# A change to a kernel

A Trainium2 kernel in Tile for eight cores. Each change is traced through the code before it is run; then its result is given, and at the end why.

## The inputs

From the reference program:

~~~python
kernel_name = 'mk_perceiver_d1_seqx_r4_216559'
~~~

The reference program's inputs, by name, type and shape, before any split over the cores:

~~~text
x: bfloat16 [1, 256, 512]
ctx_512: bfloat16 [1, 4096, 128]
L0_xattn_Wq: bfloat16 [2048, 512]
L0_xattn_w_kc_q: bfloat16 [16, 128, 384]
L0_xattn_w_kc_kv: bfloat16 [16, 128, 128]
L0_xattn_W_qr: bfloat16 [16, 384, 64]
L0_xattn_W_kr: bfloat16 [16, 128, 64]
L0_xattn_Wo: bfloat16 [512, 2048]
L0_attn_ln_w: bfloat16 [512]
L0_attn_ln_b: bfloat16 [512]
L0_attn_W_in: bfloat16 [512, 1536]
L0_attn_W_out: bfloat16 [512, 512]
L0_ffn_w1: bfloat16 [1408, 512]
L0_ffn_w2: bfloat16 [512, 1408]
L0_ffn_w3: bfloat16 [1408, 512]
~~~

## The kernel

This version passes the check below.

~~~python
from contextlib import ExitStack
import numpy as np
import ml_dtypes
from concourse import mybir
import concourse.bass as bass
from concourse.mybir import AluOpType as A, ActivationFunctionType as AF, AxisListType as AX, EngineType as ET
BF = mybir.dt.bfloat16
F32 = mybir.dt.float32
G8 = [list(range(8))]
ALLAX = ("core_a", "core_b", "hbm")
MAGIC = 12582912.0
EPS = 1e-5
SYNC = mybir.DependencyInfo(mybir.DependencyClass.Sync, mybir.DependencyReason.DATA)
def input_shard_spec():
    return {
        "ctx_512": (None, ALLAX, None),
        "L0_xattn_Wq": (ALLAX, None),
        "L0_xattn_w_kc_q": (ALLAX, None, None),
        "L0_xattn_w_kc_kv": (ALLAX, None, None),
        "L0_xattn_W_qr": (ALLAX, None, None),
        "L0_xattn_W_kr": (ALLAX, None, None),
        "L0_xattn_Wo": (None, ALLAX),
        "L0_ffn_w1": (ALLAX, None),
        "L0_ffn_w3": (ALLAX, None),
        "L0_ffn_w2": (None, ALLAX),
    }
def _tables():
    bf = ml_dtypes.bfloat16
    dim = 384
    inv = 1.0 / 10000.0 ** (np.arange(0, dim, 2, dtype=np.float64) / dim)
    inv = np.repeat(inv, 2)
    tok = np.array([2 * p + qt for qt in range(2) for p in range(128)], dtype=np.float64)
    ang = inv[:, None] * tok[None, :]
    cos, sin = np.cos(ang), np.sin(ang)
    sinp = np.concatenate([sin[192:], -sin[:192]], axis=0)
    qtab = np.stack([cos, sinp], axis=1).reshape(3, 128, 2, 256).transpose(1, 0, 2, 3)
    qtab = np.ascontiguousarray(qtab).reshape(128, 3 * 2 * 256).astype(bf)
    dim = 128
    inv = 1.0 / 10000.0 ** (np.arange(0, dim, 2, dtype=np.float64) / dim)
    inv = np.repeat(inv, 2)
    pos = np.arange(4096, dtype=np.float64)
    ang = pos[:, None] * inv[None, :]
    cos, sin = np.cos(ang), np.sin(ang)
    sins = np.concatenate([-sin[:, :64], sin[:, 64:]], axis=1)
    kvtab = np.stack([cos.reshape(8, 128, 4, 128), sins.reshape(8, 128, 4, 128)], axis=2)
    kvtab = np.ascontiguousarray(kvtab).reshape(8, 128, 1024).astype(bf)
    inv = 1.0 / 10000.0 ** (np.arange(0, 16, 2, dtype=np.float64) / 16)
    pos = np.arange(256, dtype=np.float64)
    ang = np.repeat(pos[:, None] * inv[None, :], 2, axis=1)
    C = np.ones((256, 2, 4, 32))
    C[..., :16] = np.cos(ang)[:, None, None, :]
    S = np.zeros((256, 2, 4, 16))
    sg = np.sin(ang) * np.tile([-1.0, 1.0], 8)[None, :]
    S[:] = sg[:, None, None, :]
    sc = 1.0 / np.sqrt(32.0)
    C[:, 0] *= sc
    S[:, 0] *= sc
    tab = np.concatenate([C.reshape(256, 256), S.reshape(256, 128)], axis=1)
    rtab = np.zeros((8, 128, 384), np.float32)
    for r in range(8):
        for g in range(4):
            rtab[r, 32 * g:32 * g + 32] = tab[32 * r:32 * r + 32]
    return qtab, kvtab, rtab.astype(np.float32)
def _consts():
    bf = ml_dtypes.bfloat16
    ident = np.eye(128, dtype=np.float32)
    sel = np.zeros((128, 2, 4, 32), np.float32)
    for r in range(8):
        for a in range(16):
            for qt in range(2):
                sel[16 * r + a, qt, :, 2 * a + qt] = 1.0
    i32 = np.tile(np.eye(32, dtype=np.float32), (4, 4))
    bones = np.kron(np.eye(4, dtype=np.float32), np.ones((32, 32), np.float32))
    return np.concatenate([ident, sel.reshape(128, 256), i32, bones], axis=1).astype(bf)
def kernel(tc, ins, outs):
    nc = tc.nc
    V, S, P, T = nc.vector, nc.scalar, nc.gpsimd, nc.tensor
    qtab_h, kvtab_h, rtab_h = _tables()
    cst_h = _consts()
    d_qtab = nc.inline_tensor(qtab_h, name="qtab")
    d_kvtab = nc.inline_tensor(kvtab_h, name="kvtab")
    d_rtab = nc.inline_tensor(rtab_h, name="rtab")
    d_cst = nc.inline_tensor(cst_h, name="cstb")
    x = ins["x"]
    ctx = ins["ctx_512"]
    Wq = ins["L0_xattn_Wq"]
    wkcq = ins["L0_xattn_w_kc_q"]
    wkckv = ins["L0_xattn_w_kc_kv"]
    Wqr = ins["L0_xattn_W_qr"]
    Wkr = ins["L0_xattn_W_kr"]
    Wo = ins["L0_xattn_Wo"]
    Win = ins["L0_attn_W_in"]
    Wout = ins["L0_attn_W_out"]
    lnw = ins["L0_attn_ln_w"]
    lnb = ins["L0_attn_ln_b"]
    w1, w2, w3 = ins["L0_ffn_w1"], ins["L0_ffn_w2"], ins["L0_ffn_w3"]
    out = outs[0]
    def mm(o, l, r, start=True, stop=True):
        return T.matmul(o, lhsT=l, rhs=r, start=start, stop=stop)
    with ExitStack() as stack, tc.sbuf_pool(name="sb", bufs=1) as sb, tc.sbuf_pool(name="wk", bufs=1) as wk, tc.manual_schedule():
        xt = sb.tile([128, 2, 512], BF, name="xt")
        kv = sb.tile([128, 4, 128], BF, name="kv")
        kvt = sb.tile([128, 2, 4, 128], BF, name="kvt")
        cst = sb.tile([128, 640], BF, name="cst")
        wqn = sb.tile([128, 2, 512], BF, name="wqn")
        wkr = sb.tile([128, 2, 64], BF, name="wkr")
        wkcq_t = sb.tile([128, 2, 384], BF, name="wkcq_t")
        qtab = sb.tile([128, 3, 2, 256], BF, name="qtab")
        wqr = sb.tile([128, 3, 2, 64], BF, name="wqr")
        wkv_t = sb.tile([128, 2, 128], BF, name="wkv_t")
        wo_t = sb.tile([128, 4, 256], BF, name="wo_t")
        xr4 = sb.tile([128, 512], BF, name="xr4")
        rtab = sb.tile([128, 384], F32, name="rtab")
        win = sb.tile([128, 4, 1536], BF, name="win")
        wout = sb.tile([128, 4, 512], BF, name="wout")
        lr = sb.tile([128, 2, 4], BF, name="lr")
        w1n = sb.tile([88, 2, 512], BF, name="w1n")
        w3n = sb.tile([88, 2, 512], BF, name="w3n")
        w2n = sb.tile([128, 4, 176], BF, name="w2n")
        late = {}
        nc.sync.dma_start(out=xt[:], in_=x[0].rearrange("(p i) d -> p i d", i=2))
        pid = nc.sync.partition_id()
        S.dma_start(out=kv[:], in_=ctx[0].rearrange("(p j) d -> p j d", j=4))
        S.dma_start(out=cst[:, 0:128], in_=d_cst[:, 0:128])
        nc.sync.dma_start(out=kvt[:].rearrange("p s j d -> p s (j d)"), in_=d_kvtab[bass.ds(pid, 1), :, :].rearrange("o p (s f) -> p (o s) f", s=2))
        nc.sync.dma_start(out=wqn[:], in_=Wq.rearrange("(h k) d -> k h d", h=2))
        nc.sync.dma_start(out=wkr[:], in_=Wkr.rearrange("h d r -> d h r"))
        for h in range(2):
            nc.sync.dma_start(out=wqr[:, :, h, :], in_=Wqr[h].rearrange("(c p) r -> p c r", p=128))
        nc.sync.dma_start(out=wkcq_t[:], in_=wkcq.rearrange("h k q -> k h q"))
        nc.sync.dma_start(out=qtab[:], in_=d_qtab[:, :].rearrange("p (c s f) -> p c s f", c=3, s=2))
        nc.sync.dma_start(out=w1n[:], in_=w1.rearrange("(i p) d -> p i d", p=88))
        nc.sync.dma_start(out=w3n[:], in_=w3.rearrange("(i p) d -> p i d", p=88))
        nc.sync.dma_start(out=w2n[:], in_=w2.rearrange("(j p) c -> p j c", p=128))
        ident = cst[:, 0:128]
        sel4 = cst[:, 128:384].rearrange("p (q c t) -> p q (c t)", q=2, c=4)
        i32x4 = cst[:, 384:512]
        bones = cst[:, 512:640]
        c512 = sb.tile([128, 1], BF, name="c512")
        V.memset(c512[:], 1.0 / 512.0)
        wmf = sb.tile([128, 2], F32, name="wmf")
        wmb = sb.tile([128, 2], BF, name="wmb")
        warm = sb.tile([128, 512], BF, name="warm")
        V.memset(warm[:], 0.0)
        onef = sb.tile([128, 128], F32, name="onef")
        V.memset(onef[:], 1.0)
        mhalf = sb.tile([128, 2], F32, name="mhalf")
        V.memset(mhalf[:], -0.5)
        magc = sb.tile([128, 2], F32, name="magc")
        V.memset(magc[:, 0:1], MAGIC)
        V.memset(magc[:, 1:2], -MAGIC)
        wst = sb.tile([128, 4], F32, name="wst")
        V.memset(wst[:], 0.0)
        kvr = sb.tile([128, 4, 130], BF, name="kvr")
        V.memset(kvr[:, :, 128:130], 1.0)
        par = sb.tile([128, 2, 514], BF, name="par")
        P4 = sb.tile([128, 128], F32, name="P4")
        kvTa = sb.tile([128, 256], BF, name="kvTa")
        kvTb = sb.tile([128, 256], BF, name="kvTb")
        KV = [sb.tile([128, 8, 260], BF, name=f"KV{i}") for i in range(2)]
        KT = [sb.tile([128, 8, 256], BF, name=f"KT{i}") for i in range(2)]
        xc = sb.tile([128, 2, 512], BF, name="xc")
        hT = sb.tile([128, 4, 2, 128], BF, name="hT")
        wqT = sb.tile([128, 4, 2, 128], BF, name="wqT")
        qkT = sb.tile([128, 2, 256], BF, name="qkT")
        W2 = sb.tile([128, 3, 2, 64], BF, name="W2")
        wkrT = sb.tile([128, 128], BF, name="wkrT")
        qT = sb.tile([128, 2, 256], BF, name="qT")
        RS = sb.tile([128, 256], F32, name="RS")
        D2 = sb.tile([128, 2, 128], F32, name="D2")
        qr = sb.tile([128, 256], BF, name="qr")
        M = sb.tile([128, 2, 512], BF, name="M")
        Mm = sb.tile([128, 2], BF, name="Mm")
        Q1 = sb.tile([128, 8, 4, 176], BF, name="Q1")
        Q3 = sb.tile([128, 8, 4, 176], BF, name="Q3")
        Q2 = sb.tile([128, 11, 512], BF, name="Q2")
        sn1 = sb.tile([128, 704], BF, name="sn1")
        sn3 = sb.tile([128, 704], BF, name="sn3")
        sA = sb.tile([128, 512], BF, name="sA")
        sB = sb.tile([48, 512], BF, name="sB")
        swb = sb.tile([128, 3], F32, name="swb")
        wp = sb.tile([128, 4, 1536], BF, name="wp")
        wop = sb.tile([128, 4, 512], BF, name="wop")
        wom = sb.tile([128, 4], BF, name="wom")
        bwr = sb.tile([128, 384], F32, name="bwr")
        lwT = sb.tile([128, 8], F32, name="lwT")
        brep = sb.tile([128, 4, 32], BF, name="brep")
        xcL = sb.tile([128, 128], F32, name="xcL")
        xcN = sb.tile([32, 512], BF, name="xcN")
        mux = sb.tile([128, 2], F32, name="mux")
        ctxN = sb.tile([128, 4, 128], BF, name="ctxN")
        ctxT = sb.tile([128, 4, 128], BF, name="ctxT")
        rden = sb.tile([128, 2, 2], F32, name="rden")
        recv = sb.tile([128, 2, 514], BF, name="recv")
        wsr = sb.tile([128, 8, 4], F32, name="wsr")
        KTR = sb.tile([128, 8, 128], BF, name="KTR")
        VR = sb.tile([128, 8, 128], BF, name="VR")
        fr = sb.tile([32, 8, 512], BF, name="fr")
        cc = stack.enter_context(tc.collective(
            replica_groups=G8, sems=17,
            shared_outs=[KT[0][:], KT[1][:], KV[0][:], KV[1][:], wsr[:], Q1[:], Q3[:], recv[:], KTR[:], VR[:], Q2[:], fr[:]]))
        incs = {}
        def send(k, dst, src, **kw):
            incs[k] = cc.remote_dma_broadcast_einops(dst, src, remote_sem=cc.sems[k], **kw)
        def wait(k, t):
            cc.wait_inc(cc.sems[k], incs[k], acquire=[t])
        px_ = stack.enter_context(tc.psum_pool(name="px", bufs=1))
        def X(shape, dt, nm):
            return px_.tile(shape, dt, name=nm, tag="X", bufs=2)
        def OA(shape, dt, nm):
            return px_.tile(shape, dt, name=nm, tag="OA", bufs=1)
        def OB(shape, dt, nm):
            return px_.tile(shape, dt, name=nm, tag="OB", bufs=1)
        def dummy(scr, n, cols=256):
            for _ in range(n):
                mm(scr[:, 0:cols], warm[:, 0:128], warm[:, 0:cols])
        with tc.psum_pool(name="ps", bufs=1) as ps:
            def SS(nm):
                return ps.tile([128, 2, 512], F32, name=nm, tag="S", bufs=2)
            def SB(nm):
                return ps.tile([128, 2, 1024], BF, name=nm, tag="S", bufs=2)
            scr = OA([128, 512], F32, "scr")
            dummy(scr, 8, 512)
            st = wk.tile([128, 6], F32, name="st")
            mv = wk.tile([128, 2], F32, name="mv")
            sx = wk.tile([128, 2], F32, name="sx")
            mu_1 = wk.tile([128, 1], F32, name="mu_1")
            jx = wk.tile([128, 512], BF, name="jx")
            vv = wk.tile([128, 2], F32, name="vv")
            rs = wk.tile([128, 2], F32, name="rs")
            S.copy(jx[:, 0:2], warm[:, 0:2])
            S.activation(jx[:], xt[:, 1, :], AF.Copy, accum_out=sx[:, 0:1])
            V.bn_stats(st[:], xt[:, 0, :])
            V.bn_aggr(mv[:], st[:])
            V.tensor_scalar(mu_1[:], sx[:, 0:1], 1.0 / 512.0, None, A.mult)
            V.tensor_scalar(xc[:, 0, :], xt[:, 0, :], mv[:, 0:1], None, A.subtract)
            V.tensor_scalar(xc[:, 1, :], xt[:, 1, :], mu_1[:], None, A.subtract)
            S.activation(jx[:], xc[:, 1, :], AF.Square, accum_out=sx[:, 1:2])
            kf = kvr[:, :, 0:128]
            t1 = wk.tile([128, 4, 128], BF, name="t1")
            t2 = wk.tile([128, 4, 128], BF, name="t2")
            V.tensor_tensor(t1[:], kv[:], kvt[:, 0], A.mult)
            V.tensor_tensor(t2[:, :, 0:64], kv[:, :, 64:128], kvt[:, 1, :, 0:64], A.mult)
            V.tensor_tensor(t2[:, :, 64:128], kv[:, :, 0:64], kvt[:, 1, :, 64:128], A.mult)
            ph = [SB("ph"), SB("ph")]
            for i in range(2):
                for c in range(4):
                    T.transpose(ph[i][:, 0, c * 128:(c + 1) * 128], xc[:, i, c * 128:(c + 1) * 128], ident)
            S.copy(hT[:, :, 0, :], ph[0][:, 0, 0:512].rearrange("p (c k) -> p c k", c=4))
            V.tensor_copy(hT[:, :, 1, :], ph[1][:, 0, 0:512].rearrange("p (c k) -> p c k", c=4))
            V.tensor_tensor(kf, t1[:], t2[:], A.add)
            V.tensor_scalar(vv[:, 0:1], mv[:, 1:2], EPS, None, A.add)
            V.tensor_scalar(vv[:, 1:2], sx[:, 1:2], 1.0 / 512.0, EPS, A.mult, A.add)
            P.tensor_tensor(rs[:], vv[:], mhalf[:], A.pow)
            P.tensor_copy(W2[0:64, 0:2], wqr[64:128, 1:3])
            P.tensor_copy(W2[0:64, 2], wqr[64:128, 0])
            P.tensor_copy(W2[64:128, 0], wqr[0:64, 2])
            P.tensor_copy(W2[64:128, 1:3], wqr[0:64, 0:2])
            for i in range(2):
                P.tensor_scalar(D2[:, i, :], ident, rs[:, i:i + 1], None, A.mult)
            pw = [OB([128, 512], BF, "pw0"), X([128, 512], BF, "pw1")]
            for h in range(2):
                for c in range(4):
                    T.transpose(pw[h][:, c * 128:(c + 1) * 128], wqn[:, h, c * 128:(c + 1) * 128], ident)
            S.copy(wqT[:, :, 0, :], pw[0][:].rearrange("p (c k) -> p c k", c=4))
            V.tensor_copy(wqT[:, :, 1, :], pw[1][:].rearrange("p (c k) -> p c k", c=4))
            ptr = X([128, 512], BF, "ptr")
            for j in range(4):
                T.transpose(ptr[:, j * 128:(j + 1) * 128], kvr[:, j, 0:128], ident)
            S.copy(kvTa[:], ptr[:, 0:256])
            S.copy(kvTb[:], ptr[:, 256:512])
            send(0, KT[0][:], kvTa[:], repeat="R p f -> S p R f")
            send(1, KV[0][:], kvr[:, 0:2, :].rearrange("p j d -> p (j d)"), repeat="R p f -> S p R f")
            send(2, KT[1][:], kvTb[:], repeat="R p f -> S p R f")
            send(3, KV[1][:], kvr[:, 2:4, :].rearrange("p j d -> p (j d)"), repeat="R p f -> S p R f")
            wait(0, KT[0][:])
            wait(1, KV[0][:])
            wait(2, KT[1][:])
            wait(3, KV[1][:])
            pq = [SS("pq0"), SS("pq1")]
            for h in range(2):
                for c in range(4):
                    mm(pq[h][:, 0, 0:256], wqT[:, c, h, :], hT[:, c, :, :], start=(c == 0), stop=(c == 3))
            V.tensor_copy(qkT[:, 0, :], pq[0][:, 0, 0:256])
            anchor = S.copy(qkT[:, 1, :], pq[1][:, 0, 0:256])
            qcs = []
            ps_ob = OB([128, 1, 512], F32, "pb2")
            def qbig(c, pb):
                for h in range(2):
                    mm(pb[:, 0, h * 256:(h + 1) * 256], wkcq_t[:, h, c * 128:(c + 1) * 128], qkT[:, h, :])
                qb = wk.tile([128, 2, 256], BF, name="qb", bufs=3)
                S.copy(qb[:].rearrange("p h q -> p (h q)"), pb[:, 0, :])
                qc = wk.tile([128, 2, 2, 256], BF, name="qc", bufs=3)
                for v in range(2):
                    eng = P if (c, v) == (0, 1) else V
                    eng.tensor_tensor(qc[:, v], qb[:], qtab[:, c, v:v + 1, :].broadcast_to([128, 2, 256]), A.mult)
                qcs.append(qc)
            pkt = X([128, 128], BF, "pkt")
            T.transpose(pkt[:], wkr[:].rearrange("p h r -> p (h r)"), ident)
            V.tensor_copy(wkrT[:], pkt[:])
            qbig(0, SS("pb0"))
            qbig(1, SS("pb1"))
            qbig(2, ps_ob)
            dummy(scr, 5)
            prs = X([128, 256], F32, "prs")
            pqr = X([128, 256], F32, "pqr")
            order = [(0, 0), (1, 0), (1, 1), None, (2, 0), (0, 1), (2, 1)]
            for cv in order:
                if cv is None:
                    mm(prs[:], onef[:], D2[:].rearrange("p i f -> p (i f)"))
                    S.copy(RS[:], prs[:])
                    continue
                c, v = cv
                for h in range(2):
                    mm(pqr[64 * h:64 * h + 64, :], (wqr, W2)[v][:, c, h, :], qcs[c][:, v, h, :], start=(c == 0 and v == 0), stop=(c == 2 and v == 1))
            V.tensor_tensor(qr[:], pqr[:], RS[:], A.mult)
            jw = wk.tile([128, 1024], BF, name="qo", bufs=2)
            dummy(scr, 2)
            pqt = [SS("pqt0"), SS("pqt1")]
            for h in range(2):
                mm(pqt[h][:, 0, 0:256], wkrT[64 * h:64 * h + 64, :], qr[64 * h:64 * h + 64, :])
            V.tensor_copy(qT[:, 0, :], pqt[0][:, 0, 0:256])
            S.copy(qT[:, 1, :], pqt[1][:, 0, 0:256])
            S.activation(jw[0:88, :], w1n[:].rearrange("p i d -> p (i d)"), AF.Abs, accum_out=wst[0:88, 0:1])
            dummy(scr, 2)
            def later(out_, in_):
                i = nc.sync.dma_start(out=out_, in_=in_)
                tc.add_manual_dep(i.ins, anchor.ins.name, SYNC, reason="after kv")
                return i
            for c in range(4):
                later(xr4[32 * c:32 * c + 32, :], x[0, bass.ds(pid * 32, 32), :])
            later(wo_t[:], Wo.rearrange("(j p) c -> p j c", p=128))
            later(wkv_t[:], wkckv.rearrange("h k d -> k h d"))
            later(wout[:], Wout.rearrange("(j p) f -> p j f", p=128))
            later(lr[:, 0, :], lnw.rearrange("(p b) -> p b", b=4))
            later(lr[:, 1, :], lnb.rearrange("(p b) -> p b", b=4))
            later(cst[:, 128:640], d_cst[:, 128:640])
            later(win[:], Win.rearrange("(p b) n -> p b n", b=4))
            later(rtab[:], d_rtab[bass.ds(pid, 1), :, :].rearrange("o p f -> (o p) f"))
            po = [OA([128, 2, 256], F32, "poA"), OB([128, 2, 256], F32, "poB")]
            def scores(g):
                t, r = g // 8, g % 8
                s_ = SS("s_")
                for l in range(2):
                    mm(s_[:, l, :], KT[t][:, r, l * 128:(l + 1) * 128], qT[:].rearrange("p h q -> p (h q)"))
                pp = wk.tile([128, 2, 512], BF, name="pp", bufs=4)
                S.activation(pp[:], s_[:], AF.Exp)
                return pp
            def av(g, pp):
                t, r = g // 8, g % 8
                for l in range(2):
                    for k in range(4):
                        mm(po[k // 2][:, k % 2, 0:129], pp[:, l, k * 128:(k + 1) * 128],
                           KV[t][:, r, l * 130:l * 130 + 129], start=(g == 0 and l == 0 and k % 2 == 0), stop=(g == 15 and l == 1 and k % 2 == 1))
            isw = wk.tile([128, 3], F32, name="isw")
            def wsum_a():
                V.tensor_reduce(wst[0:88, 1:2], w3n[:].rearrange("p i d -> p (i d)"), AX.X, A.add, apply_absolute_value=True)
                V.tensor_reduce(wst[:, 2:3], w2n[:].rearrange("p j c -> p (j c)"), AX.X, A.add, apply_absolute_value=True)
                send(4, wsr[:], wst[:], repeat="R p f -> S p R f")
                wait(4, wsr[:])
            def wsum_b():
                wsum = late["ws"]
                pwx = X([128, 3], F32, "pwx")
                mm(pwx[:], onef[:], wsum[:])
                V.tensor_scalar(swb[:], pwx[:], 1.0 / (1408.0 * 512.0), EPS, A.mult, A.max)
                V.reciprocal(isw[:], swb[:])
            def M_m():
                pwm = X([128, 2], F32, "pwm")
                for h in range(2):
                    for j in range(4):
                        mm(pwm[:, h:h + 1], wo_t[:, j, h * 128:(h + 1) * 128], c512[:], start=(j == 0), stop=(j == 3))
                V.tensor_copy(wmf[:], pwm[:])
                V.tensor_copy(wmb[:], wmf[:])
            def M_a(h):
                pw_ = X([128, 512], BF, "pw_")
                for j in range(4):
                    T.transpose(pw_[:, j * 128:(j + 1) * 128], wo_t[:, j, h * 128:(h + 1) * 128], ident)
                woT = wk.tile([128, 512], BF, name="woT", bufs=2)
                V.tensor_scalar(woT[:], pw_[:], wmf[:, h:h + 1], None, A.subtract)
                late["woT", h] = woT
            def M_b(h):
                pm = X([128, 512], F32, "pm")
                mm(pm[:], wkv_t[:, h, :], late["woT", h][:])
                V.tensor_copy(M[:, h, :], pm[:])
            def M_c():
                pmm = X([128, 2], F32, "pmm")
                for h in range(2):
                    mm(pmm[:, h:h + 1], wkv_t[:, h, :], wmb[:, h:h + 1])
                V.tensor_copy(Mm[:], pmm[:])
            def quant(wn, k, np_):
                n = wn.shape[1] * wn.shape[2]
                wf = wn[:].rearrange("p i d -> p (i d)")
                qo = wk.tile([128, 1024], BF, name="qo", bufs=2)
                V.tensor_scalar(qo[0:np_, 0:n], wf, isw[0:np_, k:k + 1], 192.0, A.mult, A.add)
                V.tensor_scalar(qo[0:np_, 0:n], qo[0:np_, 0:n], 191.0, 193.0, A.max, A.min)
                late["qo", k] = qo
            def q13(k, sn, Qd, sem):
                qo = late["qo", k]
                px = X([128, 4, 176], BF, "px")
                for i in range(2):
                    for b in range(4):
                        T.transpose(px[:, b, 88 * i:88 * i + 88], qo[0:88, i * 512 + b:(i + 1) * 512:4], ident[0:88, 0:88])
                V.tensor_scalar(sn[:], px[:].rearrange("p c f -> p (c f)"), 192.0, None, A.subtract)
                send(sem, Qd[:].rearrange("p r b f -> p r (b f)"), sn[:], repeat="R p f -> S p R f")
            def w2t():
                qo = late["qo", 2]
                px = X([128, 512], BF, "pxa")
                px2 = X([48, 512], BF, "pxb")
                for j in range(4):
                    T.transpose(px[:, j * 128:(j + 1) * 128], qo[:, j * 176:j * 176 + 128], ident)
                for j in range(4):
                    T.transpose(px2[:, j * 128:(j + 1) * 128], qo[:, j * 176 + 128:j * 176 + 176], ident)
                V.tensor_scalar(sA[:], px[:], 192.0, None, A.subtract)
                V.tensor_scalar(sB[:], px2[:], 192.0, None, A.subtract)
            def rope(src, c0, dst, ns, rr=None, bias=None, o=None, V=V, mid=None):
                o = c0 if o is None else o
                n = 128 * ns
                ka = wk.tile([128, 256], F32, name="ka", bufs=2)
                kb = wk.tile([128, 8, 8, 2], F32, name="kb", bufs=2)
                s0 = src[:, o:o + n]
                sv = s0.rearrange("p (s i w) -> p s i w", s=4 * ns, w=2)
                tv = rtab[:, 256 + c0 // 2:256 + c0 // 2 + n // 2].rearrange("p (s i w) -> p s i w", s=4 * ns, w=2)
                V.tensor_tensor(ka[:, 0:n], s0, rtab[:, c0:c0 + n], A.mult)
                V.tensor_tensor(kb[:, 0:4 * ns, :, 0], sv[:, :, 0:8, 1], tv[:, :, :, 0], A.mult)
                V.tensor_tensor(kb[:, 0:4 * ns, :, 1], sv[:, :, 0:8, 0], tv[:, :, :, 1], A.mult)
                kav = ka[:, 0:n].rearrange("p (s f) -> p s f", s=4 * ns)
                if rr is None:
                    dv = dst.rearrange("p (s f) -> p s f", s=4 * ns)
                    V.tensor_tensor(dv[:, :, 0:16], kav[:, :, 0:16], kb[:, 0:4 * ns].rearrange("p s i w -> p s (i w)"), A.add)
                    V.tensor_copy(dv[:, :, 16:32], kav[:, :, 16:32])
                else:
                    if mid:
                        mid()
                    V.tensor_tensor(kav[:, :, 0:16], kav[:, :, 0:16], kb[:, 0:4 * ns].rearrange("p s i w -> p s (i w)"), A.add)
                    V.scalar_tensor_tensor(dst, ka[:, 0:n], rr, bias, A.mult, A.add)
            def win_a():
                V.tensor_copy(lwT[:].rearrange("p (s b) -> p s b", s=2), lr[:])
                V.tensor_copy(brep[:], lr[:, 1, :].unsqueeze(2).broadcast_to([128, 4, 32]))
            def win_b():
                pbw = X([128, 384], F32, "pbw")
                for b in range(4):
                    for g in range(4):
                        mm(pbw[32 * g:32 * g + 32, :].rearrange("p (s h f) -> p s h f", s=3, h=4), brep[:, b, :],
                           win[:, b, :].rearrange("p (s h g f) -> p s h g f", s=3, h=4, g=4)[:, :, :, g, :], start=(b == 0), stop=(b == 3))
                bws = wk.tile([128, 384], F32, name="bws")
                V.tensor_copy(bws[:], pbw[:])
                rope(bws, 0, bwr[:, 0:256], 2, V=P)
                P.tensor_copy(bwr[:, 256:384], bws[:, 256:384])
            def win_c(b):
                V.tensor_scalar(wp[:, b, :], win[:, b, :], lwT[:, b:b + 1], None, A.mult)
            def side_x():
                st2 = wk.tile([128, 6], F32, name="st2")
                V.bn_stats(st2[:], xr4[:])
                V.bn_aggr(mux[:], st2[:])
                for c in range(4):
                    sl = slice(32 * c, 32 * c + 32)
                    V.tensor_scalar(xcL[sl, :], xr4[sl, c * 128:(c + 1) * 128], mux[sl, 0:1], None, A.subtract)
                V.tensor_scalar(xcN[:], xr4[0:32, :], mux[0:32, 0:1], None, A.subtract)
            def side_wout():
                sm = wk.tile([128, 4], F32, name="sm_")
                jk = wk.tile([128, 1024], BF, name="qa", bufs=1)
                for b in range(4):
                    V.tensor_scalar(jk[:, (b % 2) * 512:(b % 2) * 512 + 512], wout[:, b, :], 0.0, 0.0, A.add, A.add, accum_out=sm[:, b:b + 1])
                nmw = wk.tile([128, 4], F32, name="nmw")
                V.tensor_scalar(nmw[:], sm[:], 1.0 / 512.0, None, A.mult)
                V.tensor_copy(wom[:], nmw[:])
                for b in range(4):
                    P.tensor_scalar(wop[:, b, :], wout[:, b, :], nmw[:, b:b + 1], None, A.subtract)
            def wsum_r():
                wsum = wk.tile([128, 3], F32, name="wsum")
                V.tensor_reduce(wsum[:], wsr[:, :, 0:3].rearrange("p r f -> p f r"), AX.X, A.add)
                late["ws"] = wsum
            sides = {0: [wsum_a], 2: [side_x, lambda: P.tensor_copy(P4[:], i32x4)], 3: [wsum_r, M_m, wsum_b],
                     4: [lambda: quant(w1n, 0, 88), lambda: M_a(0)], 5: [lambda: M_a(1), lambda: quant(w3n, 1, 88)],
                     6: [lambda: q13(0, sn1, Q1, 5), lambda: M_b(0)], 7: [lambda: M_b(1), side_wout], 8: [lambda: q13(1, sn3, Q3, 6), M_c],
                     9: [win_a] + [lambda b=b: win_c(b) for b in range(4)],
                     10: [lambda: quant(w2n, 2, 128)]}
            pps = [scores(0), scores(1)]
            dummy(po[0][:].rearrange("p q f -> p (q f)"), 4)
            for g in range(16):
                if g + 2 < 16:
                    pps.append(scores(g + 2))
                av(g, pps[g])
                for f in sides.get(g, []):
                    f()
            def project(po, pM, first):
                for h in range(2):
                    V.reciprocal(rden[:, h, :], po[h][:, :, 128])
                for qt in range(2):
                    S.activation(ctxN[:, 2 * qt, :], po[0][:, qt, 0:128], AF.Copy, scale=rden[:, 0, qt:qt + 1])
                    V.tensor_scalar(ctxN[:, 2 * qt + 1, :], po[1][:, qt, 0:128], rden[:, 1, qt:qt + 1], None, A.mult)
                pct = [X([128, 256], BF, "pct0"), X([128, 256], BF, "pct1")]
                for qt in range(2):
                    for h in range(2):
                        T.transpose(pct[qt][:, h * 128:(h + 1) * 128], ctxN[:, 2 * qt + h, :], ident)
                if first:
                    rcl = wk.tile([128, 4], F32, name="rcl")
                    req = wk.tile([128, 4], BF, name="req")
                    rqs = wk.tile([128, 1], F32, name="rqs")
                    rdv = rden[:].rearrange("p h q -> p (h q)")
                    V.tensor_scalar(rcl[:], rdv, 1e-28, 1e24, A.max, A.min)
                    V.scalar_tensor_tensor(req[:], rcl[:], 1.0, rdv, A.mult, A.is_equal, accum_out=rqs[:])
                V.tensor_copy(ctxT[:, 0:2, :].rearrange("p k d -> p (k d)"), pct[0][:])
                S.copy(ctxT[:, 2:4, :].rearrange("p k d -> p (k d)"), pct[1][:])
                pM = pM()
                pmn = X([128, 4], F32, "pmn")
                for qt in range(2):
                    for h in range(2):
                        mm(pM[qt], ctxT[:, 2 * qt + h, :], M[:, h, :], start=(h == 0), stop=(h == 1))
                    for h in range(2):
                        mm(pmn[:, qt:qt + 1], ctxT[:, 2 * qt + h, :], Mm[:, h:h + 1], start=(h == 0), stop=(h == 1))
                if first:
                    pfl = pmn[:, 2:3]
                    mm(pfl, onef[:], rqs[:])
                V.tensor_copy(par[:, 0, 0:512], pM[0])
                S.copy(par[:, 1, 0:512], pM[1])
                V.tensor_copy(par[:, :, 512], pmn[:, 0:2])
                if first:
                    V.tensor_scalar(par[:, :, 513], pfl.broadcast_to([128, 2]), 511.5, None, A.is_lt)
            def rescale(po):
                mxp = wk.tile([128, 4, 8], F32, name="mxp")
                nmx = wk.tile([128, 4], F32, name="nmx")
                for h in range(2):
                    for qt in range(2):
                        k = 2 * h + qt
                        for t in range(2):
                            for r in range(0, 8, 2):
                                sm = X([128, 512], F32, "sm")
                                mm(sm[:], qT[:, h, qt * 128:qt * 128 + 128], KT[t][:, r:r + 2, :])
                                V.tensor_reduce(mxp[:, k, 4 * t + r // 2:4 * t + r // 2 + 1], sm[:], AX.X, A.max)
                        V.tensor_reduce(nmx[:, k:k + 1], mxp[:, k, :], AX.X, A.max, negate=True)
                for h in range(2):
                    for qt in range(2):
                        k = 2 * h + qt
                        for t in range(2):
                            for r in range(8):
                                sm = X([128, 256], F32, "sm")
                                mm(sm[:], qT[:, h, qt * 128:qt * 128 + 128], KT[t][:, r, :])
                                pn = wk.tile([128, 256], BF, name="pn", bufs=2)
                                S.activation(pn[:], sm[:], AF.Exp, bias=nmx[:, k:k + 1])
                                ptp = X([128, 256], BF, "ptp")
                                for l in range(2):
                                    T.transpose(ptp[:, l * 128:l * 128 + 128], pn[:, l * 128:l * 128 + 128], ident)
                                ptq = wk.tile([128, 256], BF, name="ptq", bufs=2)
                                V.tensor_copy(ptq[:], ptp[:])
                                for l in range(2):
                                    mm(po[h][:, qt, 0:129], ptq[:, l * 128:l * 128 + 128], KV[t][:, r, l * 130:l * 130 + 129],
                                       start=(qt == 0 and t == 0 and r == 0 and l == 0), stop=(qt == 1 and t == 1 and r == 7 and l == 1))
            project(po, lambda: [SS("pM0")[:, 0, :], SS("pM1")[:, 0, :]], True)
            send(7, recv[:], par[:], rearrange="R (S a) q f -> S (R a) q f")
            wait(7, recv[:])
            win_b()
            w2t()
            R1 = OB([128, 512], F32, "R1")
            mm(R1[:], i32x4[0:32, :], xcN[:], start=True, stop=False)
            px_scr = OA([128, 512], F32, "pxs")
            dummy(px_scr, 2)
        with tc.psum_pool(name="pt", bufs=1, reuse_waits="tile") as pt:
            def B(tag, shape, dt, nm):
                return pt.tile(shape, dt, name=nm, tag=tag, bufs=1)
            def LT(nm):
                return X([128, 130], F32, nm)
            fli = sb.tile([1, 1], mybir.dt.int32, name="fli")
            def tail(first, R1):
                scr = B("D", [128, 512], F32, "scr2")
                L1 = LT("L1")
                for qt in range(2):
                    mm(L1[:, 128:130], sel4[:, qt, :], recv[:, qt, 512:514], start=(qt == 0), stop=(qt == 1))
                for c in range(4):
                    for qt in range(2):
                        mm(L1[32 * c:32 * c + 32, 0:128], sel4[:, qt, 0:32], recv[:, qt, c * 128:(c + 1) * 128], start=(qt == 0), stop=(qt == 1))
                for qt in range(2):
                    mm(R1[:], sel4[:, qt, :], recv[:, qt, 0:512], start=False, stop=(qt == 1))
                Yb = wk.tile([128, 128], BF, name="Yb")
                V.tensor_tensor(Yb[:].rearrange("p (b f) -> p f b", b=4), L1[:, 0:128].rearrange("p (f b) -> p f b", b=4), xcL[:].rearrange("p (f b) -> p f b", b=4), A.add)
                YT = wk.tile([128, 4, 32], BF, name="YT")
                V.transpose(YT[:].rearrange("p b t -> p (b t)"), Yb[:])
                L1s = wk.tile([128, 130], F32, name="L1s")
                jq = wk.tile([128, 512], BF, name="jq")
                ss1 = wk.tile([128, 1], F32, name="ss1")
                S.activation(jq[:], R1[:], AF.Square, accum_out=ss1[:])
                S.copy(L1s[:], L1[:])
                v2 = wk.tile([128, 2], F32, name="v2")
                rr = sb.tile([128, 2], F32, name="rr")
                pK = OA([128, 128], F32, "pK")
                pVQ = B("A", [128, 2, 128], F32, "pVQ")
                for s, dst in ((1, pK[:]), (2, pVQ[:, 1, :]), (0, pVQ[:, 0, :])):
                    for b in range(4):
                        for g in range(4):
                            mm(dst[32 * g:32 * g + 32, :].rearrange("p (h f) -> p h f", h=4), YT[:, b, :],
                               wp[:, b, s * 512:(s + 1) * 512].rearrange("p (h g f) -> p h g f", h=4, g=4)[:, :, g, :], start=(b == 0), stop=(b == 3))
                kf2 = wk.tile([128, 128], BF, name="kf2")
                def rr0():
                    V.tensor_scalar(v2[:, 0:1], ss1[:], (1.0 + EPS) / 512.0, EPS * EPS, A.mult, A.add)
                    P.tensor_tensor(rr[:, 0:1], v2[:, 0:1], mhalf[:, 0:1], A.pow)
                rope(pK, 128, kf2[:], 1, rr[:, 0:1], bwr[:, 128:256], 0, mid=rr0)
                KTs = sb.tile([128, 128], BF, name="KTs")
                V.transpose(KTs[:], kf2[:])
                Vs = sb.tile([128, 128], BF, name="Vs")
                Vf = wk.tile([128, 128], F32, name="Vf")
                S.activation(Vf[:], pVQ[:, 1, :], AF.Copy, scale=rr[:, 0:1])
                send(8 if first else 14, KTR[:], KTs[:], repeat="R p f -> S p R f")
                P.tensor_tensor(Vs[:], Vf[:], bwr[:, 256:384], A.add)
                send(9 if first else 15, VR[:], Vs[:], repeat="R (u a) f -> S (R a) u f", sizes={"a": 16})
                qf = wk.tile([128, 128], BF, name="qf")
                rope(pVQ[:, 0, :], 0, qf[:], 1, rr[:, 0:1], bwr[:, 0:128], 0)
                qTs = wk.tile([128, 128], BF, name="qTs")
                V.transpose(qTs[:], qf[:])
                if first:
                    send(10, Q2[:, 0:8, :], sA[:], repeat="R (u a) f -> S (R a) u f", sizes={"a": 16})
                    send(11, Q2[:, 8:11, :], sB[:], repeat="R (u a) f -> S (R a) u f", sizes={"a": 16})
                wait(8 if first else 14, KTR[:])
                wait(9 if first else 15, VR[:])
                if first:
                    wait(5, Q1[:])
                    wait(6, Q3[:])
                    wait(10, Q2[:, 0:8, :])
                    wait(11, Q2[:, 8:11, :])
                xrc = sb.tile([128, 128], F32, name="xrc")
                xrh = sb.tile([128, 128], BF, name="xrh")
                xrl = sb.tile([128, 128], BF, name="xrl")
                rx1 = wk.tile([128, 1], F32, name="rx1")
                x1c = wk.tile([128, 128], F32, name="x1c")
                mu1 = wk.tile([128, 1], F32, name="mu1")
                P.tensor_tensor(x1c[:], L1s[:, 0:128], xcL[:], A.add)
                P.tensor_tensor(mu1[:], L1s[:, 128:129], mux[:, 0:1], A.add)
                V.tensor_scalar(v2[:, 1:2], ss1[:], 1.0 / 512.0, EPS, A.mult, A.add)
                P.tensor_tensor(rr[:, 1:2], v2[:, 1:2], mhalf[:, 0:1], A.pow)
                if first:
                    P.tensor_copy(fli[:], L1s[0:1, 129:130])
                P.tensor_scalar(rx1[:], rr[:, 1:2], 1.0, None, A.add)
                P.tensor_scalar(xrc[:], x1c[:], rx1[:], None, A.mult)
                P.tensor_copy(xrh[:], xrc[:])
                P.tensor_tensor(xrl[:], xrc[:], xrh[:], A.subtract)
                dummy(scr, 10)
                nm = wk.tile([128, 4], F32, name="nm")
                den = wk.tile([128, 4], F32, name="den")
                Pn = wk.tile([128, 4, 256], BF, name="Pn")
                pS = [B("B", [128, 256], F32, "pS0"), B("C", [128, 256], F32, "pS1"), OB([128, 256], F32, "pS2"), OA([128, 256], F32, "pS3")]
                for hh in range(4):
                    for g in range(4):
                        sl = slice(32 * g, 32 * g + 32)
                        mm(pS[hh][sl, :].rearrange("p (r t) -> p r t", r=8), qTs[sl, 32 * hh:32 * hh + 32], KTR[sl, :, 32 * hh:32 * hh + 32])
                for hh in range(4):
                    V.tensor_reduce(nm[:, hh:hh + 1], pS[hh][:], AX.X, A.max, negate=True)
                    S.activation(Pn[:, hh, :].rearrange("p (i r a) -> p r i a", i=2, r=8), pS[hh][:].rearrange("p (r i a) -> p r i a", r=8, i=2), AF.Exp, bias=nm[:, hh:hh + 1], accum_out=den[:, hh:hh + 1])
                R2 = [B("A", [128, 256], F32, "R2a"), B("D", [128, 256], F32, "R2b")]
                def r2_init(lh, cs):
                    for c in cs:
                        for ch in range(4):
                            mm(R2[c // 2][32 * ch:32 * ch + 32, (c % 2) * 128:(c % 2) * 128 + 128], ident[:, 32 * c:32 * c + 32], (xrh, xrl)[lh][:],
                               start=(c % 2 == 0 and lh == 0), stop=False)
                PTs = wk.tile([128, 4, 2, 128], BF, name="PTs")
                rd = wk.tile([128, 4], F32, name="rd")
                Dq = wk.tile([128, 4, 32], BF, name="Dq")
                RDs = wk.tile([128, 128], F32, name="RDs")
                pP = [X([128, 2, 2, 128], BF, "pP0"), B("B", [128, 2, 2, 128], BF, "pP1")]
                dummy(R2[1], 3)
                for hh in range(4):
                    for i in range(2):
                        T.transpose(pP[hh % 2][:, hh // 2, i, :], Pn[:, hh, i * 128:(i + 1) * 128], ident)
                    (lambda: dummy(R2[1], 1), lambda: dummy(R2[1], 1), lambda: r2_init(0, (0, 1)), lambda: r2_init(0, (2, 3)))[hh]()
                    if hh == 3:
                        V.reciprocal(rd[:], den[:])
                    V.tensor_copy(PTs[:, hh], pP[hh % 2][:, hh // 2])
                V.tensor_tensor(Dq[:], i32x4[:, 0:32].unsqueeze(1).broadcast_to([128, 4, 32]), rd[:].unsqueeze(2).broadcast_to([128, 4, 32]), A.mult)
                pC = B("C", [128, 128], F32, "pC")
                pRD = LT("pRD")
                for hh in range(4):
                    for i in range(2):
                        for g in range(4):
                            mm(pC[32 * g:32 * g + 32, 32 * hh:32 * hh + 32], VR[:, 2 * g + i, 32 * hh:32 * hh + 32], PTs[:, hh, i, 32 * g:32 * g + 32], start=(i == 0), stop=(i == 1))
                mm(pRD[:, 0:128], bones, Dq[:].rearrange("p h q -> p (h q)"))
                V.tensor_copy(RDs[:], pRD[:, 0:128])
                r2_init(1, range(4))
                c2T = wk.tile([128, 4, 32], BF, name="c2T")
                V.tensor_tensor(c2T[:].rearrange("p h q -> p (h q)"), pC[:], RDs[:], A.mult)
                L2 = LT("L2")
                for hh in range(4):
                    for c in range(4):
                        mm(L2[32 * c:32 * c + 32, 128:129], c2T[:, hh, :], wom[:, hh:hh + 1], start=(hh == 0), stop=(hh == 3))
                for hh in range(4):
                    for c in range(4):
                        mm(L2[32 * c:32 * c + 32, 0:128], c2T[:, hh, :], wop[:, hh, c * 128:(c + 1) * 128], start=(hh == 0), stop=(hh == 3))
                for w in range(2):
                    for hh in range(4):
                        for c in range(4):
                            mm(R2[w][32 * c:32 * c + 32, :], c2T[:, hh, :], wop[:, hh, w * 256:(w + 1) * 256], start=False, stop=(hh == 3))
                x2c = wk.tile([128, 128], F32, name="x2c")
                V.tensor_tensor(x2c[:], L2[:, 0:128], xrc[:], A.add)
                amx = wk.tile([128, 2], F32, name="amx")
                ss2 = wk.tile([128, 2], F32, name="ss2")
                jq2 = wk.tile([128, 512], BF, name="jq2")
                V.tensor_reduce(amx[:, 0:1], R2[0][:], AX.X, A.max, apply_absolute_value=True)
                V.tensor_scalar(amx[:, 0:1], amx[:, 0:1], EPS * EPS ** 0.5, None, A.max)
                S.activation(jq2[:, 0:256], R2[0][:], AF.Square, accum_out=ss2[:, 0:1])
                V.tensor_reduce(amx[:, 1:2], R2[1][:], AX.X, A.max, apply_absolute_value=True)
                S.activation(jq2[:, 256:512], R2[1][:], AF.Square, accum_out=ss2[:, 1:2])
                am_ = wk.tile([128, 1], F32, name="am_")
                V.tensor_scalar(am_[:], amx[:, 0:1], amx[:, 1:2], None, A.max)
                rc = wk.tile([128, 1], F32, name="rc")
                V.reciprocal(rc[:], am_[:])
                tq = wk.tile([128, 128], F32, name="tq")
                V.tensor_scalar(tq[:], x2c[:], rc[:], 127.0, A.mult, A.mult)
                vs2 = wk.tile([128, 1], F32, name="vs2")
                V.tensor_scalar(vs2[:], ss2[:, 0:1], ss2[:, 1:2], 1.0 / 512.0, A.add, A.mult)
                xq = wk.tile([128, 128], BF, name="xq")
                V.tensor_scalar(xq[:].rearrange("p (b f) -> p f b", b=4), tq[:].rearrange("p (f b) -> p f b", b=4), MAGIC, MAGIC, A.add, A.subtract)
                vs3 = wk.tile([128, 1], F32, name="vs3")
                V.tensor_scalar(vs3[:], vs2[:], EPS, None, A.add)
                rs2 = wk.tile([128, 1], F32, name="rs2")
                P.tensor_tensor(rs2[:], vs3[:], mhalf[:, 0:1], A.pow)
                xqT = wk.tile([128, 4, 32], BF, name="xqT")
                V.transpose(xqT[:].rearrange("p b t -> p (b t)"), xq[:])
                scr = OA([128, 512], F32, "scr3")
                dummy(scr, 6)
                pA = [OA([128, 192], F32, "pA0"), B("B", [128, 160], F32, "pA1")]
                pB = [OB([128, 192], F32, "pB0"), B("A", [128, 160], F32, "pB1")]
                UU = ((0, 6), (6, 11))
                for pz, Qz, u0, u1 in ((pA[0], Q1, 0, 6), (pA[1], Q1, 6, 11), (pB[0], Q3, 0, 6), (pB[1], Q3, 6, 11)):
                    for b in range(4):
                        for g in range(4):
                            mm(pz[32 * g:32 * g + 32, :].rearrange("p (u s a) -> p u s a", u=u1 - u0, s=2), xqT[:, b, :],
                               Qz[:, 2 * g:2 * g + 2, b, 16 * u0:16 * u1].rearrange("p s (u a) -> p u s a", a=16), start=(b == 0), stop=(b == 3))
                am1 = wk.tile([128, 1], F32, name="am1")
                V.tensor_scalar(am1[:], am_[:], rs2[:], EPS, A.mult, A.max)
                hsa = wk.tile([128, 1], F32, name="hsa")
                V.tensor_scalar(hsa[:], swb[:, 0:1], am1[:], 0.5 / 127.0, A.mult, A.mult)
                x2f = wk.tile([128, 128], F32, name="x2f")
                sb_ = wk.tile([128, 1], F32, name="sb_")
                V.tensor_scalar(sb_[:], swb[:, 1:2], am1[:], 1.0 / 127.0, A.mult, A.mult)
                mu2 = wk.tile([128, 1], F32, name="mu2")
                V.tensor_tensor(mu2[:], mu1[:], L2[:, 128:129], A.add)
                kk = wk.tile([128, 1], F32, name="kk")
                V.tensor_tensor(kk[:], hsa[:], sb_[:], A.mult)
                ik = wk.tile([128, 1], F32, name="ik")
                V.reciprocal(ik[:], kk[:])
                ek = wk.tile([128, 1], F32, name="ek")
                P.tensor_scalar(ek[:], ik[:], EPS / 127.0, None, A.mult)
                kw = wk.tile([128, 1], F32, name="kw")
                P.tensor_tensor(kw[:], kk[:], swb[:, 2:3], A.mult)
                P.tensor_scalar(x2f[:], x2c[:], mu2[:], None, A.add)
                th = wk.tile([128, 352], F32, name="th")
                ab = wk.tile([128, 352], F32, name="ab")
                ub = wk.tile([128, 352], F32, name="ub")
                ah = wk.tile([128, 2], F32, name="ah")
                SL = [slice(32 * u0, 32 * u1) for u0, u1 in UU]
                for w in range(2):
                    S.activation(th[:, SL[w]], pA[w][:], AF.Tanh, scale=hsa[:])
                for w in range(2):
                    V.scalar_tensor_tensor(ab[:, SL[w]], th[:, SL[w]], 1.0, pA[w][:], A.add, A.mult)
                for w in range(2):
                    V.tensor_tensor(ub[:, SL[w]], ab[:, SL[w]], pB[w][:], A.mult)
                for w in range(2):
                    V.tensor_reduce(ah[:, w:w + 1], ub[:, SL[w]], AX.X, A.max, apply_absolute_value=True)
                ah4 = wk.tile([128, 2, 4], F32, name="ah4")
                V.tensor_tensor(ah4[:], ah[:].unsqueeze(2).broadcast_to([128, 2, 4]),
                                bones.rearrange("p (g t) -> p g t", g=4)[:, :, 0].unsqueeze(1).broadcast_to([128, 2, 4]), A.mult)
                pmx = B("C", [128, 8], F32, "pmx")
                scr = B("D", [128, 512], F32, "scr4")
                dummy(scr, 9)
                mm(pmx[:], P4[:], ah4[:].rearrange("p w g -> p (w g)"))
                j8 = wk.tile([128, 8], F32, name="j8")
                km = wk.tile([128, 1], F32, name="km")
                V.tensor_scalar(j8[:], pmx[:], 1.0 / 127.0, ek[:], A.mult, A.max, accum_out=km[:])
                s2 = wk.tile([128, 1], F32, name="s2")
                V.reciprocal(s2[:], km[:])
                hqT = wk.tile([128, 11, 32], BF, name="hqT")
                sh = wk.tile([128, 1], F32, name="sh")
                P.tensor_tensor(sh[:], km[:], kw[:], A.mult)
                pO = LT("pO")
                dummy(scr, 5)
                tq2 = th
                hq = wk.tile([128, 352], BF, name="hq")
                V.tensor_scalar(tq2[:, 0:224], ub[:, 0:224], s2[:], MAGIC, A.mult, A.add)
                S.activation(tq2[:, 224:352], ub[:, 224:352], AF.Identity, bias=magc[:, 0:1], scale=s2[:])
                V.tensor_scalar(hq[:, 0:224], tq2[:, 0:224], MAGIC, None, A.subtract)
                S.activation(hq[:, 224:352], tq2[:, 224:352], AF.Identity, bias=magc[:, 1:2], scale=1.0)
                for u0, u1 in ((0, 7), (7, 11)):
                    sl = slice(32 * u0, 32 * u1)
                    V.transpose(hqT[:, u0:u1, :].rearrange("p u t -> p (u t)"), hq[:, sl])
                    for u in range(u0, u1):
                        for c in range(4):
                            mm(pO[32 * c:32 * c + 32, 0:128], hqT[:, u, :], Q2[:, u, c * 128:(c + 1) * 128], start=(u == 0), stop=(u == 10))
                fo = sb.tile([128, 128], BF, name="fo")
                V.scalar_tensor_tensor(fo[:], pO[:, 0:128], sh[:], x2f[:], A.mult, A.add)
                send(12 if first else 16, fr[:].rearrange("t r (c f) -> t r c f", c=4), fo[:], repeat="R (c t) f -> S t R c f", sizes={"c": 4})
                wait(12 if first else 16, fr[:])
            tail(True, R1)
            unsafe = nc.values_load(fli[:], min_val=0, max_val=8)
            with tc.If(unsafe > 0):
                po = [OA([128, 2, 256], F32, "poA"), OB([128, 2, 256], F32, "poB")]
                rescale(po)
                project(po, lambda: [B("A", [128, 512], F32, "pM0")[:], B("B", [128, 512], F32, "pM1")[:]], False)
                send(13, recv[:], par[:], rearrange="R (S a) q f -> S (R a) q f")
                wait(13, recv[:])
                R1 = OB([128, 512], F32, "R1")
                mm(R1[:], i32x4[0:32, :], xcN[:], start=True, stop=False)
                tail(False, R1)
            nc.sync.dma_start(out=out[0].rearrange("(r t) f -> t r f", r=8), in_=fr[:])
~~~

## The check

Each version is built for the chip and then run in the instruction-level simulator with its race detector on. The run must end, and the outputs must be finite and agree with the reference within bounds. A version can fail by a data race, a semaphore race, a deadlock, NaN or inf, wrong values, a read of memory that it has not written, or a refusal by the build. The simulator fills memory that was never written with NaN and refuses most reads of bytes that still belong to an earlier tile. Tile gives a tile its slot at its first write; tiles of one tag take their slots in the order in which the code first writes them, while other ready work may be reordered; a deadlock over slots is found when the kernel is built.

## Change 1, to the kernel above

~~~diff
--- before.py
+++ after.py
@@ -493,15 +493,15 @@
                 for qt in range(2):
                     for h in range(2):
                         T.transpose(pct[qt][:, h * 128:(h + 1) * 128], ctxN[:, 2 * qt + h, :], ident)
+                V.tensor_copy(ctxT[:, 0:2, :].rearrange("p k d -> p (k d)"), pct[0][:])
+                S.copy(ctxT[:, 2:4, :].rearrange("p k d -> p (k d)"), pct[1][:])
                 if first:
                     rcl = wk.tile([128, 4], F32, name="rcl")
                     req = wk.tile([128, 4], BF, name="req")
-                    rqs = wk.tile([128, 1], F32, name="rqs")
+                    rqs = wk.tile([128, 1], BF, name="rqs")
                     rdv = rden[:].rearrange("p h q -> p (h q)")
                     V.tensor_scalar(rcl[:], rdv, 1e-28, 1e24, A.max, A.min)
                     V.scalar_tensor_tensor(req[:], rcl[:], 1.0, rdv, A.mult, A.is_equal, accum_out=rqs[:])
-                V.tensor_copy(ctxT[:, 0:2, :].rearrange("p k d -> p (k d)"), pct[0][:])
-                S.copy(ctxT[:, 2:4, :].rearrange("p k d -> p (k d)"), pct[1][:])
                 pM = pM()
                 pmn = X([128, 4], F32, "pmn")
                 for qt in range(2):
@@ -511,12 +511,12 @@
                         mm(pmn[:, qt:qt + 1], ctxT[:, 2 * qt + h, :], Mm[:, h:h + 1], start=(h == 0), stop=(h == 1))
                 if first:
                     pfl = pmn[:, 2:3]
-                    mm(pfl, onef[:], rqs[:])
+                    mm(pfl, KV[0][:, 0, 128:129].broadcast_to([128, 128]), rqs[:])
                 V.tensor_copy(par[:, 0, 0:512], pM[0])
                 S.copy(par[:, 1, 0:512], pM[1])
                 V.tensor_copy(par[:, :, 512], pmn[:, 0:2])
                 if first:
-                    V.tensor_scalar(par[:, :, 513], pfl.broadcast_to([128, 2]), 511.5, None, A.is_lt)
+                    V.tensor_scalar(par[:, :, 513], pfl.broadcast_to([128, 2]), 600.0, None, A.is_lt)
             def rescale(po):
                 mxp = wk.tile([128, 4, 8], F32, name="mxp")
                 nmx = wk.tile([128, 4], F32, name="nmx")
@@ -785,10 +785,10 @@
                 fo = sb.tile([128, 128], BF, name="fo")
                 V.scalar_tensor_tensor(fo[:], pO[:, 0:128], sh[:], x2f[:], A.mult, A.add)
                 send(12 if first else 16, fr[:].rearrange("t r (c f) -> t r c f", c=4), fo[:], repeat="R (c t) f -> S t R c f", sizes={"c": 4})
-                wait(12 if first else 16, fr[:])
             tail(True, R1)
             unsafe = nc.values_load(fli[:], min_val=0, max_val=8)
-            with tc.If(unsafe > 0):
+            with tc.If(unsafe > 0) as cmp:
+                cc.wait_inc(cc.sems[12], incs[12], acquire=[fr[:]], block_collective=True)
                 po = [OA([128, 2, 256], F32, "poA"), OB([128, 2, 256], F32, "poB")]
                 rescale(po)
                 project(po, lambda: [B("A", [128, 512], F32, "pM0")[:], B("B", [128, 512], F32, "pM1")[:]], False)
@@ -797,4 +797,7 @@
                 R1 = OB([128, 512], F32, "R1")
                 mm(R1[:], i32x4[0:32, :], xcN[:], start=True, stop=False)
                 tail(False, R1)
+                wait(16, fr[:])
+            with cmp.Else():
+                wait(12, fr[:])
             nc.sync.dma_start(out=out[0].rearrange("(r t) f -> t r f", r=8), in_=fr[:])
~~~

### Trace

**Step 1. Hunks in order.**
- `project`: the `ctxT` copies move ahead of the `rcl`/`req`/`rqs` block, and `rqs` becomes BF.
- `project`: the flag matmul's lhsT changes from `onef` to a broadcast column of `KV[0]`. The output is still `pmn[:, 2:3]`, tag X.
- `project`: the flag threshold goes from 511.5 to 600.0.
- `tail`: the wait on semaphore 12 or 16 for `fr` is removed.
- `If`: gains `as cmp` and a first instruction waiting on semaphore 12 with `block_collective=True`. `wait(16, fr[:])` is added at the end, and an `Else` holds `wait(12, fr[:])`.

**Step 2. The moved copies.** `V.tensor_copy(ctxT[:, 0:2, :]...)` reads `pct[0]`, written by the transposes above it. The moved block reads only `rden`, written by the reciprocals at the top of `project`. `rqs` is still written before `mm(pfl, ...)`. The X-tag order stays pct0, pct1, pmn, so slot order does not change.

**Step 3. Is a BF `rqs` legal and exact?** Each partition adds four results of `A.is_equal`, each 0 or 1, so the sum is an integer from 0 to 4, exact in bf16. Other `accum_out` targets in this code are F32, for instance `sm`, `den` and `km`. The DVE accumulator read is a write of a [128,1] SBUF operand, and the Trainium skill records a type rejection there only for int32. Whether the builder guards a bf16 `accum_out` as low-precision accumulation is not in the printed lines. This stays an open risk, with no line that shows a refusal.

**Step 4. The new stationary operand.** `KV[0][:, 0, 128:129].broadcast_to([128, 128])` has partition dim 128 and a free step of 0 over 128 columns. Who writes column 128? `V.memset(kvr[:, :, 128:130], 1.0)` fills it, and `send(1, KV[0][:], kvr[:, 0:2, :]...)` places `kvr[:, 0, 128]` at flat index 128 of each rank's 260. `wait(1, KV[0][:])` precedes the read, and `av` already reads that column as part of `l * 130:l * 130 + 129`. So the value is 1.0. Both operands are now bf16. The TensorE page's weight-load range for the column step, -1,023 to 1,024, contains 0. The result is sum(rqs) in every output partition, accumulated in fp32.

The matmul starts a group in the bank of `pmn[:, 0:2]`. Those groups are already closed, and the PSUM page says `first_mm` clears bits and not data, so columns 0 and 1 survive.

**Step 5. What does 600.0 do?** With every denominator in range, pfl = 128 * 4 = 512. Before, 512 < 511.5 gave 0; now 512 < 600 gives 1. Any count up to 512 gives 1, so the flag is always 1. In `tail`, `L1[:, 128:130]` sums over `sel4`: for token row 2a+qt the ones are at partitions 16r+a, r = 0..7, giving 8. `fli` becomes 8, within `max_val=8`. Every core gets 8, so all take the If branch together. No core waits for a peer that went to `Else`.

**Step 6. Does the fallback compute the same thing?** `rescale` fills `mxp[:, k, 4 * t + r // 2]`: t=0 gives 0..3, t=1 gives 4..7, so all eight columns are written before the max. `nmx` is the negated max over the 4096 keys, so `Exp` is at most 1 and each denominator at least about 1.

For `po[h]`, `start` is set only at qt=t=r=l=0. That clears the bank's bits, so the first write to the qt=1 columns overwrites, and later writes add. The last trip stops at qt=1, t=1, r=7, l=1. `ptq` pairs l*128 keys with `KV[t][:, r, l * 130:...]`, as `av` does. The ratio in `project` equals the unshifted softmax. With `first` False the flag column of `par` keeps 1.0, already written, and only `fli` ever used it. No value fault appears.

**Step 7. Can a peer's send 13 overwrite `recv` while it is still read?** Core A sends 13 inside the If. Its first instruction there is `cc.wait_inc(cc.sems[12], incs[12], acquire=[fr[:]], block_collective=True)`. Core B's send 12 carries `fo`, which depends through `pO`, `hq`, `R2`, `L1s` and `ss1` on B's matmuls reading `recv`, and through `pS` and `pC` on its reads of `KTR` and `VR`. Once A has all of 12, those reads are over everywhere.

The `acquire` names only `fr`, which send 13 does not touch. So the order rests on `block_collective=True`, whose name states that collectives are held behind the wait. Its body is not printed.

**Step 8. Can send 16 clash with send 12 in `fr`?** Both write the sender's slot of B's `fr`. A sends 16 after `wait(13, recv[:])`, which needs B's send 13, which follows B's wait on 12. So every 12 write to B has landed before a 16 write can start. The same chain covers `KTR` and `VR` with 14 and 15. Semaphores 12 and 16 are distinct, so neither increment can satisfy the other's wait.

**Step 9. Waits left after the removal.** If: 12 first, then 13, 14, 15, and finally `wait(16, fr[:])`. Else: 12. Exactly one wait on 12 is executed on either path. `tail(False, ...)` sets `incs[16]` before it is read and does not overwrite `incs[12]`. The output DMA on sync reads `fr` after the conditional, and each branch acquires it.

Is there a circular wait? Send 12 is issued in the first `tail`, before the If, and needs no peer's 12. `values_load` needs only `fli`. No cycle is found.

**Step 10. Slots and local WAR.** Tiles made inside the If are the same as before, with the same tags and order. `par`, `fo`, `KTs` and `Vs` are rewritten after their earlier sends, and these dependencies are tracked on the tiles. `cmp.Else()` directly follows its If.

**Step 11. Weighing.** The threshold forces the slow path, which is numerically equivalent, and the waits are placed so that the second round of sends follows the first. The riskiest access is the remote write of `recv` by send 13, closed by the `block_collective=True` wait. The remaining doubts are a builder guard on the bf16 `accum_out` and the exact force of that flag. The forecast is a pass.

Verdict before the run: it passes the check (chance of passing: 68 in 100).

### Result

The version passed the check.

## Why change 1 passed

A near version failed with a data race:

~~~text
concourse.bass_interp.WorkerRaceCondition: Worker process crashed during simulation: 1 (exit code 1), 2 (exit code 1), 3 (exit code 1), 4 (exit code 1), 5 (exit code 1), 6 (exit code 1), 7 (exit code 1), 8 (exit code 1)
Worker 1 raised bass_rust.RaceCondition: Multi-core race on fr_197: prior op issued by core 2, current op issued by core 2 (detected on core 0)
WRITE(fr_197) without proper synchronization with prior op WRITE(fr_197) that updates collective_12_88 to 10, but this WRITE only waited on collective_12_88 >= 0.
[cut]
~~~

From that version to this one (the hunks that bear on the fault; 2 others are left out):

~~~diff
--- before.py
+++ after.py
@@ -786,8 +786,8 @@
                 V.scalar_tensor_tensor(fo[:], pO[:, 0:128], sh[:], x2f[:], A.mult, A.add)
                 send(12 if first else 16, fr[:].rearrange("t r (c f) -> t r c f", c=4), fo[:], repeat="R (c t) f -> S t R c f", sizes={"c": 4})
-                wait(12 if first else 16, fr[:])
             tail(True, R1)
             unsafe = nc.values_load(fli[:], min_val=0, max_val=8)
-            with tc.If(unsafe > 0):
+            with tc.If(unsafe > 0) as cmp:
+                cc.wait_inc(cc.sems[12], incs[12], acquire=[fr[:]], block_collective=True)
                 po = [OA([128, 2, 256], F32, "poA"), OB([128, 2, 256], F32, "poB")]
                 rescale(po)
@@ -798,3 +798,6 @@
                 mm(R1[:], i32x4[0:32, :], xcN[:], start=True, stop=False)
                 tail(False, R1)
+                wait(16, fr[:])
+            with cmp.Else():
+                wait(12, fr[:])
             nc.sync.dma_start(out=out[0].rearrange("(r t) f -> t r f", r=8), in_=fr[:])
~~~

The weak place is `fr`, which every core writes in its peers twice once the fallback runs: by send 12, then by send 16. The threshold `600.0` makes it run, since 512 is below it. The near version took the fallback too, since the message shows core 2 writing `fr` twice.

A plain `wait` executes nothing. It delays the waiting core's own later accesses to `fr`, not send 13, which does not touch `fr`. In the near version core 0 could therefore issue send 13, and core 2 go on to send 16, with no engine having waited for 12 on core 0. The message names this pair: core 2's two writes to `fr`, detected on core 0, the first taking `collective_12_88` to 10, the second having waited only for `>= 0`.

Here `cc.wait_inc(cc.sems[12], incs[12], acquire=[fr[:]], block_collective=True)` is a real Pool wait for all eight increments of 2, 16 in all, and holds core 0's later sends. Its send 13 then follows every landed write of 12, and core 2's send 16 needs core 0's 13 through `recv`. That rule comes from the settled behaviour of `cc.wait_inc`. `wait(16, fr[:])` and the `Else` wait cover the output DMA.

In the kernel before the change the same lines stood, but `511.5` makes the flag 0 when all denominators are in range, so the second write was skipped.

On a chip. No chip run of this version is shown, and a pass in the simulator leaves that open.

The trace in hindsight. The forecast was right. Step 8 decided it: core 0's wait on 12 precedes its send 13, and 13 precedes core 2's 16.

Step 7 is false where it says of `recv`: "So the order rests on `block_collective=True`". A peer's reads of `recv` already precede its send 8, through `YT`, `ss1`, `rr` and `kf2`, and the `pS` matmuls need that send before the fallback's matmuls. Step 11 repeats it with "riskiest access is the remote write of `recv`"; the message names `fr`. Step 9 is false where it says "Exactly one wait on 12 is executed on either path": the plain wait in the `Else` executes nothing; the later read of `fr` by the output DMA waits for the count.

Step 7 read the blocking from the argument's name, a guess that held. The pass settles step 3's doubt: the builder accepts the BF `accum_out`. The sums of 512 and 8 recount correctly.

To carry over, as a rule: when a change makes a conditional second round of sends run into a buffer already written remotely, check that the second-round sender has waited for something of the receiver that follows the first round's count, for instance a send of the receiver that follows that count by a blocking wait or because that send depends on the receiver's reads of the buffer; a plain `wait_inc` need not hold a send that does not touch the buffer.
